# A change to a kernel

A Trainium2 kernel in raw Bass for eight cores. Each change is traced through the code before it is run; then its result is given, and at the end why.

## The inputs

The reference program's inputs, by name, type and shape, before any split over the cores:

~~~text
L0_attn_x: float32 [2, 1024, 128]
L0_attn_W_qkv: float32 [128, 384]
L0_attn_b_qkv: float32 [384]
L0_attn_W_proj: float32 [128, 128]
L0_attn_b_proj: float32 [128]
L0_ffn_gate_w: float32 [128, 16]
L0_ffn_gate_b: float32 [16]
L0_ffn_shared_wg: float32 [128, 64]
L0_ffn_shared_wu: float32 [128, 64]
L0_ffn_shared_wd: float32 [64, 128]
L0_ffn_experts_wg: float32 [16, 128, 64]
L0_ffn_experts_wu: float32 [16, 128, 64]
L0_ffn_experts_wd: float32 [16, 64, 128]
~~~

## The kernel

This version passes the check below. Parts that the changes do not touch are left out, as marked.

~~~python
from contextlib import ExitStack
import numpy as np
from concourse import mybir
F32 = mybir.dt.float32
F32R = mybir.dt.float32r
BF16 = mybir.dt.bfloat16
ALU = mybir.AluOpType
ACT = mybir.ActivationFunctionType
AX_X = mybir.AxisListType.X
CORES = 8
P = 128
B, T, C = 2, 1024, 128
H = 16
DH = C // H
E = 16
I = 64
NCH = E // 2
N = NCH + 1
EPS = 1e-5
SHARING = CORES // B
OWN = T // SHARING
NT = T // P
NI = OWN // P
SLAB = 512
NS = T // SLAB
TPS = SLAB // P
BANK = 512
GH = 4
NG = H // GH
JW = 32
VW = 16
DV = DH + 1
VT = H * VW + JW - VW
COPIES = 4
STAGED = 2
FIXED = COPIES - 1
KEYS = T + OWN
RAW = T + SLAB
AGAIN = SLAB
SEL = 96
SCALE = float(DH) ** -0.5
def slopes():
    start = 2.0 ** (-(2.0 ** -(np.log2(H) - 3)))
    return np.array([start * start ** i for i in range(H)], np.float32)
def two_parts(a):
    a = np.asarray(a, np.float64)
    m, e = np.frexp(a)
    high = np.ldexp(np.round(m * 4096) / 4096, e)
    return [high.astype(np.float32), (a - high).astype(np.float32)]
def order_of(core):
    r = core % SHARING
    own = np.arange(r * OWN, (r + 1) * OWN)
    return np.concatenate([own.reshape(NI, P)[::-1].reshape(-1), np.setdiff1d(np.arange(T), own)])
def key_columns(core):
    pos = order_of(core)
    at = np.concatenate([pos[:SLAB], pos[:OWN], pos[SLAB:]])
    block = np.full(KEYS, NI - 1)
    block[AGAIN:AGAIN + OWN] = 0
    return at, block
def key_column(p, s, i):
    if p == 1:
        return AGAIN + OWN + s * P
    return (AGAIN if s < NI and i == 0 else 0) + s * P
def positions(core):
    sl = slopes().astype(np.float64)
    pos = order_of(core)
    first = pos[:OWN].min()
    at, block = key_columns(core)
# ... lines 69 to 78 left out
        q_all[:, :, :, 2 + n, FIXED] = part
    for n, part in enumerate(two_parts(-sl * since[:, :, None])):
        q_all[:, :, :, 4 + n, FIXED] = part
    return {"q_all": q_all.reshape(P, -1), "k_fixed": k_fixed.reshape(GH * DH, RAW)}
def tables():
    bf = mybir.dt.np(BF16)
    sl = slopes().astype(np.float64)
    d = np.abs(np.arange(P)[:, None] - np.arange(P)[None, :])
    table = -0.5 * sl[None, :, None] * d[:, None, :]
    sel = np.zeros((SEL, NCH, 2, I), bf)
    for e in range(E):
        sel[[e, E + e, 2 * E + e], e // 2, e % 2, :] = 0.5
    return {
        "identity_bf": np.eye(P).astype(bf),
        "select": sel.reshape(SEL, NCH * P),
        "decay": table.reshape(P, -1).astype(np.float32),
        "decay_exp": np.exp(table).reshape(P, -1).astype(np.float32),
    }
EARLY = {"identity": P, "gate_w": E, "gate_b": E}
LATE = {"w_q": C, "w_k": C, "w_v": C, "w_proj": C, "b_q": C, "b_k": 1, "b_v": 1, "b_proj": C}
GU = P + NCH * 2 * P
GU_FIRST, GU_SECOND = P + 2 * P, P + 4 * 2 * P
A_, B_, SHARED_, DOWN_, C_ = range(5)
def lay_out(w):
    early = {"identity": np.eye(P, dtype=np.float32), "gate_w": w["gate_w"], "gate_b": np.tile(w["gate_b"], (P, 1))}
    late = {
        "w_q": w["W_qkv"][:, :C], "w_k": w["W_qkv"][:, C:2 * C], "w_v": w["W_qkv"][:, 2 * C:], "w_proj": w["W_proj"],
        "b_q": np.tile(w["b_qkv"][:C], (P, 1)), "b_k": w["b_qkv"][C:2 * C].reshape(C, 1),
        "b_v": w["b_qkv"][2 * C:].reshape(C, 1), "b_proj": np.tile(w["b_proj"], (P, 1)),
    }
    def chunks(a):
        return a.reshape(NCH, 2, C, I).transpose(2, 0, 1, 3).reshape(C, NCH, P)
    experts = np.stack([chunks(w["experts_wg"]), chunks(w["experts_wu"])], axis=2).reshape(C, NCH * 2 * P)
    return {
        "early": np.concatenate([early[k] for k in EARLY], axis=1),
        "late": np.concatenate([late[k] for k in LATE], axis=1),
        "gate_up": np.concatenate([w["shared_wg"], w["shared_wu"], experts], axis=1),
        "down": np.ascontiguousarray(w["experts_wd"].reshape(NCH, P, C).transpose(1, 0, 2)).reshape(P, NCH * C),
        "shared_down": w["shared_wd"],
    }
def by_partition(tokens):
    return tokens.reshape(-1, P, C).transpose(1, 0, 2).reshape(P, -1)
def columns(array, widths):
    views, at = [], 0
    for width in widths.values():
        views.append(array[:, at:at + width])
        at += width
    return views
def chunk_of(e, ns):
    return e // NCH * N + e % NCH + 1
PARTS2 = ((0, 0), (1, 0), (0, 1))
LINKS = 5
DOWN_LAG = 2
DEPTH2 = 4
RING = 4
HID = 3
SLABS_TILES = GH * NI
PAIR = 2
UNITS = GH * TPS // PAIR
LEAD = 18
TURN_AT = {0: 6, 1: 5, 2: 2, 3: 2}
TURN_LATER = 3
THIRD = 2 * UNITS
SIXTH = 6 * UNITS
ACT_SUMS = 5
SLOTS = 4
DECAYS = 2
LAST = NS * NG
def build_program(nc, d, x_in, x_out):
    with ExitStack() as ctx:
        def sem(name):
            return ctx.enter_context(nc.semaphore(name))
        def sb(name, cols, dt=F32):
            return ctx.enter_context(nc.sbuf_tensor(name, [P, cols], dt))[:, :]
# ... lines 153 to 155 left out
        early, late = sb("early", sum(EARLY.values())), sb("late", sum(LATE.values()))
        ident, gate_w, gate_b = columns(early, EARLY)
        w_q, w_k, w_v, w_proj, b_q, b_k, b_v, b_proj = columns(late, LATE)
        ident_bf = sb("identity_bf", P, BF16)
        select = sb("select", NCH * P, BF16)
        w_gu = [sb(f"w_gate_up_{k}", GU, F32R) for k in ("high", "low")]
        w_dn = [sb(f"w_down_{k}", (NCH + 1) * C, F32R) for k in ("high", "low")]
        w_gate = sb("w_route_parts", 2 * E, F32R)
        half_power = sb("half_power", NT)
# ... lines 165 to 181 left out
        hid_parts = [[sb(f"hidden_{k}{c}", SLAB, F32R) for c in range(RING)] for k in ("high", "low")]
        out_sb = sb("out_sum", SLAB)
# ... lines 184 to 212 left out
        ps = ctx.enter_context(nc.psum_tensor("psum", [P, 8 * BANK], F32))
        bank = [ps[:, b * BANK:(b + 1) * BANK] for b in range(8)]
        gate_ps, up_ps, wt_ps, aux_ps, shared_ps, out_ps = bank[0:2], bank[2:4], bank[4], bank[5], bank[6], bank[7]
        score_ps, acc_ps = bank[2:4], bank[4][:, 0:OWN]
        mx_ps, yt_ps = bank[6][:, 0:OWN], bank[6][:, OWN:2 * OWN]
        def mx_of(G):
            return mx_ps if G > 0 else acc_ps
        def tile_of(b):
            return bank[(0, 1, 7)[b % 3]]
        def score_of(u):
            if u >= SIXTH:
                return bank[(1, 7, 0, 3, 5, 2)[(u - SIXTH) % 6]]
            return bank[(2, 3)[u % 2]] if u < THIRD else bank[(5, 2, 3)[(u - THIRD) % 3]]
        def score_before(u):
            if u >= SIXTH:
                return u - 6
            return u - 2 if u < THIRD else u - 3
        def logits_of(F, s):
            return (wt_ps, aux_ps)[s][:, 0:F.tps * 2 * E].rearrange("p (n k e) -> p n k e", n=F.tps, k=2)
# ... lines 232 to 242 left out
            def __init__(self, nth, nth_low, tile, tiles, bank_, turned, turned_low, loaded=None):
                self.nth, self.nth_low, self.tile, self.tiles, self.loaded = nth, nth_low, tile, tiles, loaded
                cols = slice(tiles.start * P, tiles.stop * P)
                self.ps = bank_[:, 0:len(tiles) * P]
                self.turned = turned[:, cols]
                self.low = None if turned_low is None else turned_low[:, cols]
        stats_s, var_s, eps_s, rstd_s, xn_s, xn_ps_s, xt_s, xt_low_s = (
            sem(f"norm_{k}") for k in ("stats", "var", "eps", "rstd", "xn", "turned", "xt", "xt_low"))
        class Ffn:
            def __init__(self, name, ns, width, norms):
                self.ns, self.width, self.norms, self.tps = ns, width, norms, width // P
                self.tiles = [slice(s * self.tps, (s + 1) * self.tps) for s in range(ns)]
                self.cols = [slice(s * width, (s + 1) * width) for s in range(ns)]
                (self.logits_s, self.z_s, self.tanh_s, self.link_s, self.chosen_s, self.split_s, self.parts_s,
                 self.wt_ps_s, self.wt_s, self.gate_s, self.silu_s, self.up_s, self.gated_s, self.w_s, self.hid_s,
                 self.high_s, self.low_s, self.down_s, self.sum_s, self.turned_s, self.half_s, self.x_s) = (
                    sem(f"{name}_{k}") for k in (
                        "logits", "z", "tanh", "link", "chosen", "split", "parts", "wt_psum", "wt", "gate", "silu",
                        "up", "gated", "weights", "hidden", "hidden_high", "hidden_low", "down", "sum", "turned",
                        "half", "x_new"))
        def tiles_of(s):
            return range(s * TPS, (s + 1) * TPS)
# ... lines 265 to 267 left out
        ffn1, ffn2 = Ffn("ffn1", NS, SLAB, norm1), Ffn("ffn2", 1, OWN, [norm3])
# ... lines 269 to 285 left out
        store_s = sem("store")
        def piece(raw, w, at, size, rows=P):
            return raw, w[0][0:rows, at:at + size], w[1][0:rows, at:at + size]
        PIECES = [piece(raw_gu[:, 0:GU_FIRST], w_gu, 0, GU_FIRST),
# ... lines 290 to 292 left out
        def rows_of_head(j):
            return slice(j * JW, (j + 1) * JW)
        def exps_of(w):
            return PAIR * (w + 1)
        def gate_of(F, e):
            return gate_ps[e % 2] if F is ffn1 else bank[e % DEPTH2][:, 0:OWN]
        def up_of(F, e):
            return up_ps[e % 2] if F is ffn1 else bank[e % DEPTH2][:, OWN:2 * OWN]
        def weights_of(F, e):
            return wt_ps if F is ffn1 else (wt_ps, aux_ps)[e % 2][:, 0:OWN]
        def rows_of(c):
            return slice(0, I) if c == 0 else slice(0, P)
        def weights_low(eng, n):
            raw, high, low = PIECES[n]
            eng.wait_ge(high_s[n], 1)
            eng.tensor_tensor(low, raw, high.bitcast(F32), ALU.subtract).then_inc(low_s[n], 1)
        def split_weights(eng, F, s):
            t = F.tiles[s]
            w, p, r = wts[:, t], wts_parts[:, t], sig[:, t, 0:E]
            eng.wait_ge(F.chosen_s, s + 1)
            scale = inv[:, t].unsqueeze(2).to_broadcast([P, F.tps, E])
            eng.tensor_tensor(p[:, :, 0], w, scale, ALU.mult)
            eng.tensor_tensor(r, w, scale, ALU.mult).then_inc(F.split_s, 1)
            eng.wait_ge(F.split_s, 2 * s + 1)
            eng.tensor_tensor(p[:, :, 1], r, p[:, :, 0], ALU.subtract)
            eng.tensor_tensor(w, r, p[:, :, 0], ALU.subtract).then_inc(F.split_s, 1)
            eng.wait_ge(F.split_s, 2 * s + 2)
            eng.tensor_tensor(p[:, :, 2], w, p[:, :, 1], ALU.subtract).then_inc(F.parts_s, 1)
        def split_hidden(eng, F, n, done):
            rows = rows_of(n % N)
            eng.wait_ge(F.high_s, n + 1)
            eng.tensor_tensor(hid_parts[1][n % RING][rows, 0:F.width], hid[n % HID][rows, 0:F.width],
                              hid_parts[0][n % RING][rows, 0:F.width].bitcast(F32), ALU.subtract).then_inc(done, 1)
        with nc.Block() as block:
            @block.sync
            def _(sp):
                def load_decay(g):
                    at = g % DECAYS * GH
                    sp.dma_start(decay[:, at:at + GH, 2 * P:3 * P],
                                 d["decay"].rearrange("p (h t) -> p h t", h=H)[:, g * GH:(g + 1) * GH]
                                 ).then_inc(decay_s[g % DECAYS], 16)
                def load_rows(s, g, copy, part):
                    times = 2 if s == 0 else 1
                    rows = raw_rows[copy::COPIES, g % STAGED, s * T:s * T + times * SLAB]
                    source = k_parts[part][g * JW:(g + 1) * JW].unsqueeze(1).to_broadcast([JW, times, SLAB])
                    sp.dma_start(rows.rearrange("p (n t) -> p n t", n=times), source).then_inc(rows_s[s][g], 16)
                def load_group(s, g):
                    if g >= STAGED:
                        sp.wait_ge(rows_done_s[s], g - STAGED + 1)
                    for copy in range(FIXED):
                        part = 0 if copy < 2 else 1
                        sp.wait_ge((k_high_s, k_low_s)[part], s + 1)
                        load_rows(s, g, copy, part)
                sp.dma_start(x[:, 0:TPS], x_in[:, 0:TPS]).then_inc(x_in_s[0], 16)
                sp.dma_start(raw_gu[:, 0:GU_FIRST], d["gate_up"][:, 0:GU_FIRST]).then_inc(raw_s[A_], 16)
                sp.dma_start(raw_gu[:, GU_FIRST:GU_SECOND],
                             d["gate_up"][:, GU_FIRST:GU_SECOND]).then_inc(raw_s[B_], 16)
                sp.dma_start(x[:, TPS:], x_in[:, TPS:]).then_inc(x_in_s[1], 16)
                sp.dma_start(ident_bf, d["identity_bf"]).then_inc(ident_bf_s, 16)
                sp.dma_start(select[0:SEL], d["select"]).then_inc(select_s, 16)
                sp.dma_start(raw_sd, d["shared_down"]).then_inc(raw_s[SHARED_], 16)
                sp.dma_start(raw_dn, d["down"]).then_inc(raw_s[DOWN_], 16)
                sp.dma_start(raw_gu[:, GU_SECOND:], d["gate_up"][:, GU_SECOND:]).then_inc(raw_s[C_], 16)
                sp.dma_start(late, d["late"]).then_inc(late_s, 16)
                sp.dma_start(q_all, d["q_all"]).then_inc(rows_init_s, 16)
                sp.dma_start(raw_rows[FIXED::COPIES],
                             d["k_fixed"].unsqueeze(1).to_broadcast([GH * DH, STAGED, RAW])).then_inc(rows_init_s, 16)
                sp.dma_start(decay_exp, d["decay_exp"].rearrange("p (h t) -> p h t", h=H)).then_inc(decay_exp_s, 16)
                sp.wait_ge(zeros_s, 4)
                for g in range(DECAYS):
                    load_decay(g)
                for g in range(NG):
                    load_group(0, g)
                for g in range(DECAYS):
                    sp.wait_ge(tile_free_s, (g + 1) * SLABS_TILES)
                    load_decay(g + DECAYS)
                for g in range(NG):
                    load_group(1, g)
                sp.wait_ge(ffn2.x_s, 1)
                sp.dma_start(x_out, x[:, 0:NI]).then_inc(store_s, 16)
                sp.wait_ge(store_s, 16)
            @block.gpsimd
            def _(pool):
                def inverse_deviation(L):
                    t = slice(L.tiles.start, L.tiles.stop)
                    pool.wait_ge(eps_s, L.nth + 1)
                    pool.tensor_tensor(rstd[:, t], var_eps[:, t], half_power[:, t], ALU.pow).then_inc(rstd_s, 1)
                def minus_mean(L):
                    t = slice(L.tiles.start, L.tiles.stop)
                    pool.wait_ge(rstd_s, L.nth + 1)
                    pool.tensor_tensor(shift[:, t], negated[:, t], rstd[:, t], ALU.mult).then_inc(shift_s, 1)
                def split_query():
                    q = q_all.rearrange("p (t c) -> p t c", c=COPIES)
                    pool.wait_ge(q_full_s, 1)
                    pool.wait_ge(rows_init_s, 32)
                    pool.tensor_copy(q[:, :, 0:3:2].bitcast(F32R),
                                     q_full.unsqueeze(2).to_broadcast([P, OWN, 2])).then_inc(q_high_s, 1)
                    pool.wait_ge(q_high_s, 1)
                    pool.tensor_tensor(q[:, :, 1], q_full, q[:, :, 0], ALU.subtract).then_inc(q_low_s, 1)
                def round_rows(s, g):
                    cols = slice(0, SLAB + OWN) if s == 0 else slice(SLAB + OWN, KEYS)
                    size = cols.stop - cols.start
                    pool.wait_ge(rows_init_s, 32)
                    pool.wait_ge(rows_s[s][g], 16 * FIXED)
                    pool.tensor_copy(k_rows[:, g, cols],
                                     raw_rows[:, g % STAGED, s * T:s * T + size]).then_inc(rows_done_s[s], 1)
                def heads_of(g, done, before):
                    for j in range(GH):
                        rows = rows_of_head(j)
                        pool.wait_ge(done, before + j)
                        pool.tensor_copy(q_heads[rows, g, j], q_turned[rows, g]).then_inc(done, 1)
                def plain_heads():
                    pool.wait_ge(q_copied_s, 1)
                    heads_of(1, q_heads_s, 0)
                    pool.wait_ge(q_heads_s, GH)
                def heads_less_top(G):
                    pool.wait_ge(top_copied_s, G + 1)
                    heads_of(G % NG, top_rows_s, G * GH)
                    pool.wait_ge(top_rows_s, (G + 1) * GH)
                def split_maxima(G):
                    p, g = divmod(G, NG)
                    if p == 0:
                        pool.wait_ge(tile_free_s, (G + 1) * SLABS_TILES)
                    else:
                        pool.wait_ge(merged_s, G - NG + 1)
                    heads = q_blocks[:, :, g].rearrange("p i (j r) -> p i j r", j=GH)
                    high, low = heads[:, :, :, FIXED], heads[:, :, :, COPIES + FIXED]
                    tops = top[:, G * SLABS_TILES:(G + 1) * SLABS_TILES].rearrange("p (j i) -> p i j", j=GH)
                    pool.tensor_copy(high.bitcast(F32R), tops).then_inc(top_link_s, 1)
                    pool.wait_ge(top_link_s, G + 1)
                    pool.tensor_tensor(low, tops, high, ALU.subtract).then_inc(top_parts_s, 1)
                def own_tile(g, s):
                    w = g * TPS + s
                    pool.wait_ge(exp_s, exps_of(w))
                    block_ = probs[:, w % SLOTS, :, s * P:(s + 1) * P]
                    pool.tensor_tensor(block_, block_, decay_exp[:, g * GH:(g + 1) * GH], ALU.mult).then_inc(decayed_s, 1)
                def delta(g):
                    b0, b1 = (slice(n * SLABS_TILES, (n + 1) * SLABS_TILES) for n in (g, NG + g))
                    pool.wait_ge(merged_s, g + 1)
                    pool.tensor_tensor(factor[:, b0], top[:, b0], top[:, b1], ALU.subtract).then_inc(delta_s, 1)
                def zeros(n):
                    quarter = DECAYS * GH * (P + SLAB) // 4
                    pool.memset(decay_all[:, n * quarter:(n + 1) * quarter], 0.0).then_inc(zeros_s, 1)
                def scale_first(g):
                    pool.wait_ge(factor_s, g + 1)
                    pool.wait_ge(y_read_s, g + 1)
                    f = factor[:, g * SLABS_TILES:(g + 1) * SLABS_TILES].rearrange("p (j i) -> p i j", j=GH)
                    pool.tensor_tensor(y_first[:, g], y_first[:, g], f.unsqueeze(3).to_broadcast([P, NI, GH, DV]),
                                       ALU.mult).then_inc(scaled_s, 1)
# ... lines 442 to 490 left out
                for G in range(LAST):
                    p, g = divmod(G, NG)
                    if G >= 2 and G + 1 < LAST:
                        split_maxima(G + 1)
                    if G == 2:
# ... lines 496 to 512 left out
                    if p == 1:
                        scale_first(g)
                    if G + 1 >= NG and G + 1 < LAST:
                        delta(G + 1 - NG)
                inverse_deviation(norm3)
                for n in range(N - 1):
                    split_hidden(pool, ffn2, n, ffn2.low_s)
            @block.scalar
            def _(act):
                def weights_high(n):
                    raw, high, _ = PIECES[n]
                    act.wait_ge(raw_s[n], 16)
                    act.activation(high, raw, ACT.Copy).then_inc(high_s[n], 1)
                def turned(L):
                    act.wait_ge(xn_ps_s, L.nth + 1)
                    act.activation(L.turned, L.ps, ACT.Copy).then_inc(xt_s, 1)
                def normalise(L, k):
                    act.wait_ge(shift_s, L.nth)
                    for n in L.tiles[k:k + 1]:
                        act.activation(x_n[:, n], x[:, n], ACT.Identity, bias=shift[:, n:n + 1],
                                       scale=rstd[:, n:n + 1]).then_inc(xn_s, 1)
                def tanh(F, s):
                    act.wait_ge(F.z_s, s + 1)
                    act.activation(wts[:, F.tiles[s]], wts[:, F.tiles[s]], ACT.Tanh, scale=0.5).then_inc(F.tanh_s, 1)
                def weights_out(F, s):
                    act.wait_ge(F.wt_ps_s, s + 1)
                    act.wait_ge(wt_zero_s, 1)
                    act.activation(wT[0:3 * E, F.cols[s]],
                                   aux_ps[0:3 * E].bitcast(BF16)[:, F.cols[s]], ACT.Copy).then_inc(F.wt_s, 1)
                def silu_of(F, n):
                    s, c = divmod(n, N)
                    rows = rows_of(c)
                    gate = shared_ps[rows, 0:F.width] if c == 0 else gate_of(F, n - s - 1)
                    if F is ffn2 and c > 0:
                        act.wait_ge(F.up_s, n)
                    else:
                        act.wait_ge(F.gate_s, n + 1)
                    if n >= HID:
                        act.wait_ge(F.hid_s, n - HID + 1)
                    act.activation(silu[n % HID][rows, 0:F.width], gate, ACT.Silu).then_inc(F.silu_s, 1)
                def hidden_high(F, n):
                    rows = rows_of(n % N)
                    if n >= RING:
                        act.wait_ge(F.down_s, n - RING + 1)
                    act.wait_ge(F.hid_s, n + 1)
                    act.activation(hid_parts[0][n % RING][rows, 0:F.width], hid[n % HID][rows, 0:F.width],
                                   ACT.Copy).then_inc(F.high_s, 1)
                def sum_out(F, s):
                    act.wait_ge(F.down_s, (s + 1) * N)
                    if s > 0:
                        act.wait_ge(F.turned_s, s)
                    act.activation(out_sb[:, 0:F.width], out_ps[:, 0:F.width], ACT.Copy).then_inc(F.sum_s, 1)
                def keys_high(s):
                    act.wait_ge(k_ps_s, s + 1)
                    if s > 0:
                        for g in range(NG):
                            act.wait_ge(rows_s[0][g], 16 * FIXED)
                    act.activation(k_parts[0].bitcast(F32R), aux_ps, ACT.Identity, bias=b_k).then_inc(k_high_s, 1)
                def first_heads():
                    act.wait_ge(q_zeros_s, NG)
                    act.wait_ge(q_turned_s, 1)
                    for j in range(2):
                        rows = rows_of_head(j)
                        act.activation(q_heads[rows, 0, j], score_ps[0][rows, 0:OWN], ACT.Copy).then_inc(first_act_s, 1)
                def query_out():
                    act.wait_ge(first_dve_s, 2)
                    act.activation(q_turned[:, 1], score_ps[0][:, OWN:2 * OWN], ACT.Copy).then_inc(q_copied_s, 1)
                def later_heads(g):
                    act.wait_ge(q_turned_s, 2)
                    for j in range(GH):
                        rows = rows_of_head(j)
                        act.activation(q_heads[rows, g, j], score_ps[1][rows, (g - 2) * OWN:(g - 1) * OWN],
                                       ACT.Copy).then_inc(later_heads_s, 1)
                def values(s):
                    act.wait_ge(v_s, s + 1)
                    act.wait_ge(v_ones_s, 1)
                    act.activation(v_heads[:, s * TPS:(s + 1) * TPS, :, 0:DH],
                                   aux_ps.rearrange("p (t h k) -> p t h k", t=TPS, h=H), ACT.Copy).then_inc(v_done_s, 1)
                def maxima(G):
                    act.wait_ge(top_turned_s, G + 1)
                    if G == 1:
                        act.wait_ge(q_heads_s, GH)
                    elif G >= NG:
                        act.wait_ge(top_rows_s, (G - NG + 1) * GH)
                    act.activation(q_turned[:, G % NG], mx_of(G), ACT.Copy).then_inc(top_copied_s, 1)
                def exp(u):
                    w, pair = divmod(u, PAIR)
                    if w >= SLOTS:
                        act.wait_ge(pv_s, w - SLOTS + 1)
                    act.wait_ge(score_s, u + 1)
                    act.activation(probs[:, w % SLOTS, 2 * pair:2 * pair + 2],
                                   score_of(u).rearrange("p (j t) -> p j t", j=2), ACT.Exp).then_inc(exp_s, 1)
                def sums(G):
                    act.wait_ge(pv_s, (G + 1) * TPS)
                    if G >= 2:
                        act.wait_ge(y_turned_s, G - 1)
                    act.activation(y_sb[:, G % 2], acc_ps, ACT.Copy).then_inc(y_s, 1)
                def factors(g):
                    act.wait_ge(delta_s, g + 1)
                    b = slice(g * SLABS_TILES, (g + 1) * SLABS_TILES)
                    act.activation(factor[:, b], factor[:, b], ACT.Exp).then_inc(factor_s, 1)
# ... lines 614 to 630 left out
                for n in range(NS * N):
# ... lines 632 to 641 left out
                    if n == 10:
                        sum_out(ffn1, 0)
                    if n == 12:
                        for k in range(TPS):
# ... lines 646 to 652 left out
                query_out()
                sum_out(ffn1, 1)
                later_heads(2)
                values(0)
# ... lines 657 to 659 left out
                for G in range(LAST):
                    for k in range(UNITS):
# ... lines 662 to 668 left out
                            keys_high(1)
                        if u == 10:
                            values(1)
                        if k == 4 and 0 < G <= ACT_SUMS:
                            sums(G - 1)
                        if k == TURN_AT.get(G, TURN_LATER) and G + 1 < LAST:
                            maxima(G + 1)
                        if k == 1 and G >= NG:
                            factors(G - NG)
                act.activation(small[:, 1:2], small[:, 0:1], ACT.Silu)
                act.wait_ge(proj_turned_s, 1)
                act.activation(yT, gate_ps[0][:, 0:OWN], ACT.Identity, bias=b_v).then_inc(proj_yt_s, 1)
                turned(norm3)
                tanh(ffn2, 0)
                for n in range(HID):
                    silu_of(ffn2, n)
                weights_out(ffn2, 0)
                for n in range(N):
                    if n > 0 and n + 2 < N:
                        silu_of(ffn2, n + 2)
                    hidden_high(ffn2, n)
                sum_out(ffn2, 0)
            @block.vector
            def _(dve):
                def moments(L):
                    tile_stats(L)
                    mean_var(L)
                    t = slice(L.tiles.start, L.tiles.stop)
                    dve.wait_ge(var_s, L.nth + 1)
                    if L in norm2 or L is norm1[1]:
                        dve.tensor_scalar(negated[:, t], mv[:, t, 0], -1.0, None, ALU.mult)
                    dve.tensor_scalar(var_eps[:, t], mv[:, t, 1], EPS, None, ALU.add).then_inc(eps_s, 1)
                def tile_stats(L):
                    if L.loaded is not None:
                        dve.wait_ge(L.loaded, 16)
                    for n in L.tiles:
                        ins = dve.bn_stats(stats[:, 6 * n:6 * (n + 1)], x[:, n])
                    ins.then_inc(stats_s, 1)
                def mean_var(L):
                    dve.wait_ge(stats_s, L.nth + 1)
                    for n in L.tiles:
                        ins = dve.bn_aggr(mv[:, n], stats[:, 6 * n:6 * (n + 1)])
                    ins.then_inc(var_s, 1)
                def normalise(L):
                    dve.wait_ge(rstd_s, L.nth + 1)
                    for n in L.tiles:
                        dve.tensor_scalar(x_n[:, n], x[:, n], mv[:, n, 0:1], rstd[:, n:n + 1],
                                          ALU.subtract, ALU.mult).then_inc(xn_s, 1)
                def turned_low(L):
                    dve.wait_ge(xt_s, L.nth + 1)
                    dve.tensor_tensor(L.low, L.ps, L.turned.bitcast(F32), ALU.subtract).then_inc(xt_low_s, 1)
                def logits(F, s):
                    w, ps_ = wts[:, F.tiles[s]], logits_of(F, s)
                    dve.wait_ge(F.logits_s, s + 1)
                    dve.tensor_tensor(w, ps_[:, :, 1], gate_b.unsqueeze(1).to_broadcast([P, F.tps, E]),
                                      ALU.add).then_inc(F.link_s, 1)
                    dve.wait_ge(F.link_s, LINKS * s + 1)
                    dve.tensor_tensor(w, w, ps_[:, :, 0], ALU.add).then_inc(F.z_s, 1)
# ... lines 727 to 743 left out
                def gated_of(F, n):
                    s, c = divmod(n, N)
                    e = n - s - 1
                    dve.wait_ge(F.silu_s, n + 1)
                    dve.wait_ge(F.up_s, e + 1)
                    if e >= 2:
                        dve.wait_ge(F.hid_s, chunk_of(e - 2, F.ns) + 1)
                    dve.tensor_tensor(gated[e % 2][:, 0:F.width], silu[n % HID][:, 0:F.width], up_of(F, e),
                                      ALU.mult).then_inc(F.gated_s, 1)
                def hidden_of(F, n):
                    s, c = divmod(n, N)
                    rows, e = rows_of(c), n - s - 1
                    to = hid[n % HID][rows, 0:F.width]
                    if n >= HID:
                        dve.wait_ge(F.low_s, n - HID + 1)
                    if c == 0:
                        dve.wait_ge(F.silu_s, n + 1)
                        dve.scalar_tensor_tensor(to, silu[n % HID][rows, 0:F.width], 0.5, shared_ps[I:2 * I, 0:F.width],
                                                 ALU.mult, ALU.mult).then_inc(F.hid_s, 1)
                        return
                    dve.wait_ge(F.gated_s, e + 1)
                    dve.wait_ge(F.w_s, e + 1)
                    dve.tensor_tensor(to, gated[e % 2][:, 0:F.width], weights_of(F, e), ALU.mult).then_inc(F.hid_s, 1)
                def chunk(F, n):
                    if n % N > 0:
                        gated_of(F, n)
                    hidden_of(F, n)
                def half_normal(F, s):
                    t = F.tiles[s]
                    dve.scalar_tensor_tensor(x[:, t], x_n[:, t], 0.5, x[:, t],
                                             ALU.mult, ALU.add).then_inc(F.half_s, 1)
                def update(F, s):
                    dve.wait_ge(F.half_s, s + 1)
                    dve.wait_ge(F.turned_s, s + 1)
                    t = F.tiles[s]
                    dve.tensor_tensor(x[:, t], shared_ps[:, 0:F.width].rearrange("p (n c) -> p n c", n=F.tps), x[:, t],
                                      ALU.add).then_inc(F.x_s, 1)
                def keys_low(s):
                    high, low = k_parts
                    dve.wait_ge(k_high_s, s + 1)
                    dve.scalar_tensor_tensor(low, aux_ps, b_k, high, ALU.add,
                                             ALU.subtract).then_inc(k_low_s, 1)
                def query():
                    dve.wait_ge(q_ps_s, 1)
                    dve.wait_ge(scaled_q_s, 1)
                    dve.tensor_tensor(q_full.rearrange("p (i c) -> p i c", i=NI),
                                      shared_ps[:, 0:OWN].rearrange("p (i c) -> p i c", i=NI),
                                      b_q.unsqueeze(1).to_broadcast([P, NI, C]), ALU.add).then_inc(q_full_s, 1)
                def first_heads():
                    dve.wait_ge(q_zeros_s, NG)
                    dve.wait_ge(q_turned_s, 1)
                    for j in range(2, GH):
                        rows = rows_of_head(j)
                        dve.tensor_copy(q_heads[rows, 0, j], score_ps[0][rows, 0:OWN]).then_inc(first_dve_s, 1)
                def tile(b):
                    G, r = divmod(b, SLABS_TILES)
                    p, g = divmod(G, NG)
# ... lines 801 to 812 left out
                def merge(G):
                    b0, b1 = (slice(n * SLABS_TILES, (n + 1) * SLABS_TILES) for n in (G - NG, G))
                    dve.wait_ge(tile_free_s, b1.stop)
                    dve.scalar_tensor_tensor(top[:, b1], top[:, b1], 0.0, top[:, b0],
                                             ALU.max, ALU.add).then_inc(merged_s, 1)
# ... lines 818 to 910 left out
            def _(pe):
                def turn(L):
                    for k, n in enumerate(L.tiles):
                        pe.wait_ge(xn_s, L.tile + k + 1)
                        ins = pe.transpose(L.ps[:, k * P:(k + 1) * P], x_n[:, n], ident)
                    ins.then_inc(xn_ps_s, 1)
                def logits(F, s):
                    pe.wait_ge(xt_low_s, F.norms[s].nth_low + 1)
                    to = logits_of(F, s)
                    for k in range(F.tps):
                        cols = slice((s * F.tps + k) * P, (s * F.tps + k + 1) * P)
                        pe.matmul(to[:, k].rearrange("p w e -> p (w e)"), xT[0][:, cols], w_gate, start=True,
                                  stop=False, skip_group_check=True)
                        ins = pe.matmul(to[:, k, 0], xT[1][:, cols], w_gate[:, 0:E], start=False, stop=True,
                                        skip_group_check=True)
                    ins.then_inc(F.logits_s, 1)
                def turn_weights(F, s):
                    pe.wait_ge(F.parts_s, s + 1)
                    if s > 0:
                        pe.wait_ge(F.wt_s, s)
                    for n in range(F.tiles[s].start, F.tiles[s].stop):
                        ins = pe.transpose(aux_ps[0:3 * E].bitcast(BF16)[:, n * P:(n + 1) * P],
                                           wts_parts[:, n].rearrange("p k e -> p (k e)"), ident_bf)
                    ins.then_inc(F.wt_ps_s, 1)
                def product(F, out, at, s):
                    for k, (a, b) in enumerate(PARTS2):
                        ins = pe.matmul(out, w_gu[a][:, at:at + P], xT[b][:, F.cols[s]], start=(k == 0), stop=(k == 2))
                    return ins
                def gate_up(F, n):
                    s, c = divmod(n, N)
                    e = n - s - 1
                    if F is ffn1 and n == 0:
                        pe.wait_ge(low_s[A_], 1)
                    if c == 0:
                        if s > 0:
                            pe.wait_ge(F.hid_s, (s - 1) * N + 1)
                        product(F, shared_ps[:, 0:F.width], 0, s).then_inc(F.gate_s, 1)
                        return
                    at = P + (c - 1) * 2 * P
                    if F is ffn1 and s == 0 and at == GU_FIRST:
                        pe.wait_ge(low_s[B_], 1)
                    if F is ffn1 and s == 0 and at == GU_SECOND:
                        pe.wait_ge(low_s[C_], 1)
                    depth = 2 if F is ffn1 else DEPTH2
                    if F is ffn2:
                        if e >= depth:
                            pe.wait_ge(F.gated_s, e - depth + 1)
                        product(F, gate_of(F, e), at, s)
                        product(F, up_of(F, e), at + P, s).then_inc(F.up_s, 1)
                        return
                    if e >= depth:
                        pe.wait_ge(F.silu_s, chunk_of(e - 2, F.ns) + 1)
                    product(F, gate_of(F, e), at, s).then_inc(F.gate_s, 1)
                    if e >= depth:
                        pe.wait_ge(F.gated_s, e - 1)
                    product(F, up_of(F, e), at + P, s).then_inc(F.up_s, 1)
                def weights(F, n):
                    s, c = divmod(n, N)
                    e = n - s - 1
                    if c == 0:
                        return
                    if c == 1:
                        pe.wait_ge(F.wt_s, s + 1)
                    if e == 0:
                        pe.wait_ge(F.z_s, 1)
                    back = 1 if F is ffn1 else 2
                    if e >= back:
                        pe.wait_ge(F.hid_s, chunk_of(e - back, F.ns) + 1)
                    pe.matmul(weights_of(F, e), select[0:SEL, (c - 1) * P:c * P], wT[0:SEL, F.cols[s]],
                              start=True, stop=True).then_inc(F.w_s, 1)
                def down(F, n):
                    s, c = divmod(n, N)
                    rows, at = rows_of(c), (NCH if c == 0 else c - 1) * C
                    if c == 0 and s > 0:
                        pe.wait_ge(F.sum_s, s)
                    if n == 0:
                        pe.wait_ge(low_s[SHARED_], 1)
                    if n == 1:
                        pe.wait_ge(low_s[DOWN_], 1)
                    pe.wait_ge(F.high_s, n + 1)
                    for k, (a, b) in enumerate(PARTS2):
                        if b == 1 and n == F.ns * N - 1:
                            pe.wait_ge(last_hidden_low_s, (ffn1, ffn2).index(F) + 1)
                        elif b == 1:
                            pe.wait_ge(F.low_s, n + 1)
                        ins = pe.matmul(out_ps[:, 0:F.width], w_dn[a][rows, at:at + C],
                                        hid_parts[b][n % RING][rows, 0:F.width],
                                        start=(c == 0 and k == 0), stop=(c == NCH and k == 2), skip_group_check=True)
                    ins.then_inc(F.down_s, 1)
                def turn_sum(F, s):
                    pe.wait_ge(F.sum_s, s + 1)
                    if s > 0:
                        pe.wait_ge(F.x_s, s)
                    pe.wait_ge(F.hid_s, min((s + 1) * N, (F.ns - 1) * N) + 1)
                    if F is ffn1 and s == NS - 1:
                        pe.wait_ge(q_full_s, 1)
                    for k in range(F.tps):
                        ins = pe.transpose(shared_ps[:, k * P:(k + 1) * P], out_sb[:, k * P:(k + 1) * P], ident)
                    ins.then_inc(F.turned_s, 1)
                def keep_clock(bank_, times):
                    for _ in range(times):
                        pe.matmul(bank_, w_gu[0][:, 0:P], xT[0][:, T - SLAB:], start=True, stop=True)
                def start_clock(times):
                    for _ in range(times):
                        pe.matmul(score_ps[1], wT[:, 0:P], wT[:, 0:SLAB], start=True, stop=True)
                def keep_warm(times):
                    for _ in range(times):
                        pe.matmul(out_ps, w_gu[0][:, 0:P], xT[0][:, 0:SLAB], start=True, stop=True)
                def chunks(F, before=lambda n: None, beside=lambda n: None, last=lambda n: None):
                    for n in range(F.ns * N):
                        before(n)
                        depth = 2 if F is ffn1 else DEPTH2
                        if F is ffn2 and n + 1 < N:
                            weights(F, n + 1)
                        if 0 < n < F.ns * N - depth:
                            gate_up(F, n + depth)
                        if F is ffn1 and n + 1 < NS * N:
                            weights(F, n + 1)
                        beside(n)
                        for m in (n - DOWN_LAG, n - DOWN_LAG + 1) if n % N == 0 else (n - DOWN_LAG,):
                            if n >= DOWN_LAG and (n - DOWN_LAG) % N != N - 1:
                                down(F, m)
                    for n in range(F.ns * N - DOWN_LAG, F.ns * N):
                        last(n)
                        down(F, n)
                def keys(s):
                    pe.matmul(aux_ps, w_k, xT2[:, s * SLAB:(s + 1) * SLAB], start=True, stop=True).then_inc(k_ps_s, 1)
                def query():
                    for i in range(NI):
                        ins = pe.matmul(shared_ps[:, i * P:(i + 1) * P], xT2[:, i * P:(i + 1) * P], w_q,
                                        start=True, stop=True)
                    ins.then_inc(q_ps_s, 1)
                def turn_query(n):
                    if n == NS * N - 2:
                        pe.wait_ge(q_low_s, 1)
                        pe.wait_ge(ffn1.gated_s, NS * NCH)
                        for half in range(2):
                            for k in range(2 * NI):
                                g, i = 2 * half + k // NI, k % NI
                                ins = pe.transpose(score_ps[half][:, k * P:(k + 1) * P], q_blocks[:, i, g], ident)
                            ins.then_inc(q_turned_s, 1)
                    else:
                        pe.wait_ge(k_low_s, 1)
                        values(0)
                def values(s):
                    for n in range(TPS):
                        at = (s * TPS + n) * P
                        ins = pe.matmul(aux_ps[:, n * P:(n + 1) * P], xT2[:, at:at + P], w_v, start=True, stop=True)
                    ins.then_inc(v_s, 1)
                def before(n):
                    if n == 11:
                        turn_sum(ffn1, 0)
                    if n == 13:
                        pe.wait_ge(ffn1.wt_s, NS)
                        turn(norm2[0])
# ... lines 1066 to 1079 left out
                def tile(b):
# ... lines 1081 to 1098 left out
                    pe.matmul(tile_of(b), q_heads[:, g, j, i * P:(i + 1) * P],
                              k_rows[:, g, at:at + SLAB], start=True, stop=True).then_inc(tile_s, 1)
                def turn_maxima(G):
                    if G == 1:
                        pe.wait_ge(ffn1.x_s, NS)
                    if G > 0:
                        pe.wait_ge(top_copied_s, G)
                    if G > 2:
                        pe.wait_ge(y_read_s, G - 2)
                    pe.wait_ge(top_parts_s, G + 1)
                    for i in range(NI):
                        ins = pe.transpose(mx_of(G)[:, i * P:(i + 1) * P], q_blocks[:, i, G % NG], ident)
                    ins.then_inc(top_turned_s, 1)
# ... lines 1112 to 1161 left out
                def turn_sums(G):
                    pe.wait_ge(y_s, G + 1)
                    pe.wait_ge(top_copied_s, min(G + 3, LAST))
                    if G > 0:
                        pe.wait_ge(y_read_s, G)
                    for i in range(NI):
                        ins = pe.transpose(yt_ps[:, i * P:(i + 1) * P], y_sb[:, G % 2, i * P:(i + 1) * P], ident)
                    ins.then_inc(y_turned_s, 1)
# ... lines 1170 to 1189 left out
                keep_warm(3)
                chunks(ffn1, before, beside, turn_query)
                pe.wait_ge(ffn1.hid_s, NS * N)
                tile(0)
                tile(1)
                turn_sum(ffn1, 1)
                for b in range(2, 11):
                    tile(b)
# ... lines 1198 to 1202 left out
                for G in range(LAST):
                    for k in range(UNITS):
# ... lines 1205 to 1219 left out
                        if u == 10:
                            pe.wait_ge(k_low_s, NS)
                            values(1)
                        if k == TURN_AT.get(G, TURN_LATER) and G + 1 < LAST:
                            turn_maxima(G + 1)
                        if k % 4 == 3 and 3 < u < LAST * UNITS - 1:
                            pv(u // 2 - 3)
                            pv(u // 2 - 2)
                        if u == LAST * UNITS - 3:
                            pv(LAST * TPS - 4)
                        if u == LAST * UNITS - 1:
                            pv(LAST * TPS - 3)
                        if k == 6 and G > 0:
                            turn_sums(G - 1)
                for w in range(LAST * TPS - 2, LAST * TPS):
                    pv(w)
                turn_sums(LAST - 1)
                pe.wait_ge(exp_s, LAST * UNITS)
                keep_clock(score_ps[1], 4)
                pe.wait_ge(y_out_s, NG)
                for i in range(NI):
                    ins = pe.transpose(gate_ps[0][:, i * P:(i + 1) * P], y[:, i], ident)
                ins.then_inc(proj_turned_s, 1)
                pe.wait_ge(proj_yt_s, 1)
                for i in range(NI):
                    ins = pe.matmul(gate_ps[1][:, i * P:(i + 1) * P], yT[:, i * P:(i + 1) * P], w_proj,
                                    start=True, stop=True)
                ins.then_inc(proj_s, 1)
                keep_clock(out_ps, 10)
                turn(norm3)
                keep_clock(out_ps, 4)
                logits(ffn2, 0)
                gate_up(ffn2, 0)
                pe.wait_ge(x_proj_s, 1)
                for n in range(1, DEPTH2 + 1):
                    gate_up(ffn2, n)
                turn_weights(ffn2, 0)
                chunks(ffn2)
                turn_sum(ffn2, 0)
WEIGHTS = {"W_qkv": "L0_attn_W_qkv", "b_qkv": "L0_attn_b_qkv", "W_proj": "L0_attn_W_proj", "b_proj": "L0_attn_b_proj",
           "gate_w": "L0_ffn_gate_w", "gate_b": "L0_ffn_gate_b", "shared_wg": "L0_ffn_shared_wg",
           "shared_wu": "L0_ffn_shared_wu", "shared_wd": "L0_ffn_shared_wd", "experts_wg": "L0_ffn_experts_wg",
           "experts_wu": "L0_ffn_experts_wu", "experts_wd": "L0_ffn_experts_wd"}
def build(nc, shapes):
    d = {key: nc.dram_tensor(name, shape, dt, kind="ExternalInput").ap() for key, name, shape, dt in shapes}
    out = nc.dram_tensor("out_0_dram", (P, NI * C), F32, kind="ExternalOutput").ap()
    tiled = "p (n c) -> p n c"
    build_program(nc, d, d["x"].rearrange(tiled, c=C), out.rearrange(tiled, c=C))
def kernel(**inputs):
    import concourse.bacc as bacc
    from concourse.bass_utils import run_bass_kernel_spmd
    x = np.asarray(inputs["L0_attn_x"])
    shared = {**tables(), **lay_out({key: np.asarray(inputs[name]) for key, name in WEIGHTS.items()})}
    in_maps, shapes = [], []
    for core in range(CORES):
        own = {"x": by_partition(x[core // SHARING][order_of(core)]), **positions(core), **shared}
        in_maps.append({f"in_{k}_dram": np.ascontiguousarray(a) for k, a in own.items()})
        shapes = [(k, f"in_{k}_dram", a.shape, mybir.dt.from_np(a.dtype)) for k, a in own.items()]
    nc = bacc.Bacc("TRN2", target_bir_lowering=False, num_devices=1)
    build(nc, shapes)
    r = run_bass_kernel_spmd(nc, in_maps, core_ids=list(range(CORES)))
    out = np.empty((B, T, C), np.float32)
    for core in range(CORES):
# ... lines 1283 to 1286 left out
~~~

## The check

Each version is built for the chip and then run in the instruction-level simulator with its race detector on. The run must end, and the outputs must be finite and agree with the reference within bounds. A version can fail by a data race, a semaphore race, a deadlock, NaN or inf, wrong values, a read of memory that it has not written, or a refusal by the build. The simulator fills memory that was never written with NaN and refuses most reads of bytes that still belong to an earlier tile.

## Change 1, to the kernel above

~~~diff
--- before.py
+++ after.py
@@ -97,6 +97,7 @@
 EARLY = {"identity": P, "gate_w": E, "gate_b": E}
 LATE = {"w_q": C, "w_k": C, "w_v": C, "w_proj": C, "b_q": C, "b_k": 1, "b_v": 1, "b_proj": C}
 GU = P + NCH * 2 * P
+TOKEN = 3
 GU_FIRST, GU_SECOND = P + 2 * P, P + 4 * 2 * P
 A_, B_, SHARED_, DOWN_, C_ = range(5)
 def lay_out(w):
@@ -558,7 +559,7 @@
                     act.activation(hid_parts[0][n % RING][rows, 0:F.width], hid[n % HID][rows, 0:F.width],
                                    ACT.Copy).then_inc(F.high_s, 1)
                 def sum_out(F, s):
-                    act.wait_ge(F.down_s, (s + 1) * N)
+                    act.wait_ge(F.down_s, (s + 1) * N if F is ffn1 else N - TOKEN)
                     if s > 0:
                         act.wait_ge(F.turned_s, s)
                     act.activation(out_sb[:, 0:F.width], out_ps[:, 0:F.width], ACT.Copy).then_inc(F.sum_s, 1)
@@ -687,7 +688,8 @@
                     if n > 0 and n + 2 < N:
                         silu_of(ffn2, n + 2)
                     hidden_high(ffn2, n)
-                sum_out(ffn2, 0)
+                    if n == N - TOKEN:
+                        sum_out(ffn2, 0)
             @block.vector
             def _(dve):
                 def moments(L):
@@ -776,7 +778,8 @@
                     dve.wait_ge(F.half_s, s + 1)
                     dve.wait_ge(F.turned_s, s + 1)
                     t = F.tiles[s]
-                    dve.tensor_tensor(x[:, t], shared_ps[:, 0:F.width].rearrange("p (n c) -> p n c", n=F.tps), x[:, t],
+                    total = shared_ps[:, 0:F.width] if F is ffn1 else out_ps[:, OWN:2 * OWN]
+                    dve.tensor_tensor(x[:, t], total.rearrange("p (n c) -> p n c", n=F.tps), x[:, t],
                                       ALU.add).then_inc(F.x_s, 1)
                 def keys_low(s):
                     high, low = k_parts
@@ -988,15 +991,31 @@
                     if n == 1:
                         pe.wait_ge(low_s[DOWN_], 1)
                     pe.wait_ge(F.high_s, n + 1)
+                    by_token = F is ffn2 and n >= N - TOKEN
                     for k, (a, b) in enumerate(PARTS2):
                         if b == 1 and n == F.ns * N - 1:
                             pe.wait_ge(last_hidden_low_s, (ffn1, ffn2).index(F) + 1)
                         elif b == 1:
                             pe.wait_ge(F.low_s, n + 1)
+                        if by_token:
+                            for i in range(NI):
+                                ins = pe.matmul(out_ps[:, OWN + i * P:OWN + (i + 1) * P],
+                                                hid_parts[b][n % RING][rows, i * P:(i + 1) * P],
+                                                w_dn[a][rows, at:at + C], start=(n == N - TOKEN and k == 0 and i == 0),
+                                                stop=(n == N - 1 and k == 2 and i == NI - 1), skip_group_check=True)
+                            continue
                         ins = pe.matmul(out_ps[:, 0:F.width], w_dn[a][rows, at:at + C],
                                         hid_parts[b][n % RING][rows, 0:F.width],
-                                        start=(c == 0 and k == 0), stop=(c == NCH and k == 2), skip_group_check=True)
-                    ins.then_inc(F.down_s, 1)
+                                        start=(c == 0 and k == 0),
+                                        stop=(c == (NCH if F is ffn1 else NCH - TOKEN) and k == 2),
+                                        skip_group_check=True)
+                    ins.then_inc(F.turned_s if by_token and n == N - 1 else F.down_s, 1)
+                def add_sum(n):
+                    if n == N - TOKEN + 1:
+                        pe.wait_ge(ffn2.sum_s, 1)
+                        for i in range(NI):
+                            pe.matmul(out_ps[:, OWN + i * P:OWN + (i + 1) * P], out_sb[:, i * P:(i + 1) * P], ident,
+                                      start=False, stop=False, skip_group_check=True)
                 def turn_sum(F, s):
                     pe.wait_ge(F.sum_s, s + 1)
                     if s > 0:
@@ -1254,8 +1273,7 @@
                 for n in range(1, DEPTH2 + 1):
                     gate_up(ffn2, n)
                 turn_weights(ffn2, 0)
-                chunks(ffn2)
-                turn_sum(ffn2, 0)
+                chunks(ffn2, last=add_sum)
 WEIGHTS = {"W_qkv": "L0_attn_W_qkv", "b_qkv": "L0_attn_b_qkv", "W_proj": "L0_attn_W_proj", "b_proj": "L0_attn_b_proj",
            "gate_w": "L0_ffn_gate_w", "gate_b": "L0_ffn_gate_b", "shared_wg": "L0_ffn_shared_wg",
            "shared_wu": "L0_ffn_shared_wu", "shared_wd": "L0_ffn_shared_wd", "experts_wg": "L0_ffn_experts_wg",
~~~

### Trace

1. The diff, hunk by hunk.
- `TOKEN = 3` is a new constant. N = 9, NCH = 8 and NI = 2 (OWN = 256), so N - TOKEN = 6.
- `sum_out`: for ffn2 the wait on `down_s` becomes 6. It reads `out_ps[:, 0:256]` (bank 7) and writes `out_sb`.
- Scalar loop: `sum_out(ffn2, 0)` moves from after the loop to after `hidden_high(ffn2, 6)`.
- `update`: for ffn2 the operand becomes `out_ps[:, 256:512]` instead of `shared_ps`.
- `down`: chunks 6, 7 and 8 of ffn2 write `out_ps[:, 256:512]` token-major. Chunk 8 increments `turned_s`.
- `add_sum`: before `down(7)`, it adds `out_sb` transposed through `ident`.
- Tail: `chunks(ffn2, last=add_sum)`, with `turn_sum(ffn2, 0)` removed.

2. The PE order in ffn2. `chunks` has ns * N = 9 trips. Trips 0 and 1 run no `down`, trip 2 runs `down(0)`, trip 5 runs `down(3)`, trip 8 runs `down(6)`. The closing loop runs `last(7)`, `down(7)`, `last(8)`, `down(8)`. `add_sum(7)` matches N - TOKEN + 1 = 7 and runs; `add_sum(8)` does nothing. `down_s` goes 1..6 for chunks 0..5, then 7 and 8 for chunks 6 and 7. `turned_s` becomes 1 after chunk 8.

3. Can the counts deadlock? `sum_out` waits for `down_s` 6, which `down(5)` supplies. `down(5)` needs `high_s` 6 and `low_s` 6, and `hidden_high(5)` stands ahead of `sum_out` on ScalarE. `hidden_high(7)` and `hidden_high(8)` follow `sum_out` and need `down_s` 4 and 5, already passed. `add_sum` waits for `sum_s` 1, which depends on nothing later on PE. The printed ffn2 waits never ask for `down_s` 9. No cycle appears in the printed lines.

4. Are the new matmuls legal and of the right shape? The stationary operand is `hid_parts[b][n % RING][rows, i * P:(i + 1) * P]`, [128 hidden, 128 tokens]. The moving operand is `w_dn[a][rows, at:at + C]`, [128 hidden, 128 channels]. Both are F32R in SBUF, and `rows_of(c)` is all 128 rows for c = 6, 7, 8. The output is [token, channel], with `at` = 5*128, 6*128 and 7*128. PARTS2 gives (0,0), (1,0), (0,1), so the same three products are kept with their roles exchanged. The `b == 1` waits stand before their matmuls. `add_sum` computes `out_sb[:, tokens].T @ ident`, both F32, giving [token, channel]. Shapes and dtypes are consistent.

5. Do the accumulation bits work? `down(0)` starts the first group and `down(5)`, c = 5 = NCH - TOKEN, stops it. `down(6)` has `start` only at k = 0, i = 0. As the Trainium skill (PSUM) states, that clears the written-bits of the whole 2 KiB bank over the written quadrants, but not the data. The i = 1 half then finds its bits clear and overwrites; k = 1 and 2 add in both halves. The first group's sum in columns 0..255 survives as data, and no later matmul adds to those columns. `add_sum`, with `start=False`, adds onto set bits. The arithmetic is right: chunks 0..5 through `out_sb`, 6..8 directly.

6. Is `out_sb` ready and intact? `add_sum` waits for `ffn2.sum_s` 1, incremented by the `activation` that writes it. Its earlier ffn1 content was read by `turn_sum(ffn1, 1)`, long before on PE; `down(5)` follows that on PE and gates the new write. This access is ordered.

7. Does dropping `turn_sum(ffn2, 0)` lose a needed wait? It held waits on `sum_s` and `hid_s`, the latter protecting `shared_ps`. `shared_ps` is no longer written here, and the `sum_s` wait lives on in `add_sum`. `update` waits for `turned_s` 1, which comes with the last matmul of `down(8)`. MATMULs complete in program order, so all of columns 256..511 are final and PE has left bank 7. The VectorE read is ordered.

8. Is the ScalarE read of bank 7 kept apart from PE? `sum_out` reads `out_ps[:, 0:256]` in all partitions. `down(6)` writes `out_ps[:, 256:512]`. Both are in `bank[7]` (512 fp32 columns), in all four quadrants. The bytes are disjoint, but the Trainium skill (PSUM) says that a different address in the same bank × quadrant still collides: two engines there at once raise the error and the reader can get wrong data.

9. What could order the two? `down(6)` waits for `pe.wait_ge(F.high_s, n + 1)`, i.e. 7, from `hidden_high(6)`, and for `low_s` 7, from GpSimd. Both can come before `sum_out` starts: `hidden_high(6)` is the instruction ahead of it. The wait for `sum_s` stands only in `add_sum`, before `down(7)`, so after all six matmuls of `down(6)`. In the other direction, `sum_out` waits for `down_s` 6, which is `down(5)` and not `down(6)`. The waits for GpSimd and VectorE in between do not mention `sum_s`. Neither access is ordered before the other.

10. Would they meet in time? When `down(5)` has finished before `hidden_high(6)` completes, that completion releases both the k = 0 matmuls of `down(6)` on PE and the 256-column read on ScalarE. When `down(5)` is the later one, its completion releases `sum_out` while PE goes straight into `down(6)`. Either way they overlap closely. Before the change the read followed `down(8)`, and nothing on PE wrote bank 7 after it.

11. Is there any different quadrant to separate them? The ScalarE operand is `out_ps[:, 0:F.width]` and the matmul output has 128 token rows, so every quadrant is shared. `add_sum`, `down(7)` and `down(8)` are safe behind `sum_s`. The hazard is exactly `down(6)` against `sum_out`.

12. Weighing. Counts, shapes, accumulation bits and the final read hold. The one fault is the unordered PE write and ScalarE read in bank 7, present on every schedule because no semaphore joins them. Wrong numbers would be only its consequence. The forecast is a PSUM bank conflict reported as a data race.

Verdict before the run: it fails with a data race (chance of passing: 9 in 100).

### Result

The version failed with a data race.

~~~text
PsumBankConflict: PSUM bank conflict (core 0): Activation READ(psum) and the earlier PE WRITE(psum) both use PSUM bank 7, partitions 0-31, and nothing orders them: the earlier instruction is PE instruction #701 and engine Activation is only synchronized with PE instructions through #697.
Prior Instruction I-2644 :  PE Matmult out=[dt.float32@psum_set+3968:[[4096, 128], [1, 128]]] in=[dt.float32r@w_down_low_set+640:[[1152, 128], [1, 128]], dt.float32r@hidden_high2_set+128:[[512, 128], [1, 128]]] start_tensor_calc=False stop_tensor_calc=False tile_size=(128, 128) tile_position=(0, 0) 
Current Instruction I-901 : ACT Activation wait:S[ffn2_down]>=6 out=[dt.float32@out_sum_set:[[512, 128], [1, 256]]] in=[dt.float32@psum_set+3584:[[4096, 128], [1, 256]], 0, 1, 0] func=ActivationFunctionType.Copy  update:S[ffn2_sum]++1
~~~

## Trying a fix

Steps 8 to 11 found it: PE #701 writes psum column 3968, the i = 1, k = 1 product of `down(6)`; `ffn2_down` 6 orders I-901, reading from 3584, only after #697. Moving the token-major sum to idle bank 6 cures it; an earlier `sum_s` wait would stall `down(6)`.

~~~diff
--- before.py
+++ after.py
@@ -779,6 +779,5 @@
                     dve.wait_ge(F.turned_s, s + 1)
                     t = F.tiles[s]
-                    total = shared_ps[:, 0:F.width] if F is ffn1 else out_ps[:, OWN:2 * OWN]
-                    dve.tensor_tensor(x[:, t], total.rearrange("p (n c) -> p n c", n=F.tps), x[:, t],
+                    dve.tensor_tensor(x[:, t], shared_ps[:, 0:F.width].rearrange("p (n c) -> p n c", n=F.tps), x[:, t],
                                       ALU.add).then_inc(F.x_s, 1)
                 def keys_low(s):
@@ -1000,5 +999,5 @@
                         if by_token:
                             for i in range(NI):
-                                ins = pe.matmul(out_ps[:, OWN + i * P:OWN + (i + 1) * P],
+                                ins = pe.matmul(shared_ps[:, i * P:(i + 1) * P],
                                                 hid_parts[b][n % RING][rows, i * P:(i + 1) * P],
                                                 w_dn[a][rows, at:at + C], start=(n == N - TOKEN and k == 0 and i == 0),
@@ -1015,5 +1014,5 @@
                         pe.wait_ge(ffn2.sum_s, 1)
                         for i in range(NI):
-                            pe.matmul(out_ps[:, OWN + i * P:OWN + (i + 1) * P], out_sb[:, i * P:(i + 1) * P], ident,
+                            pe.matmul(shared_ps[:, i * P:(i + 1) * P], out_sb[:, i * P:(i + 1) * P], ident,
                                       start=False, stop=False, skip_group_check=True)
                 def turn_sum(F, s):
~~~

PE leaves bank 7 at `down(5)`, so `sum_out` reads it alone. Bank 6 last held the shared gate and up products; `high_s` 7 follows `hid_s` 7, hence both their readers, before `down(6)` starts. Its first matmul clears the bank's bits, so stale products are overwritten. `update` still waits for `turned_s`. No count changes. The remaining risk is a left-out line that uses bank 6 late or waits for `down_s` 9. Chance of passing: 91 in 100.

The patched version passed the check.

The pass confirms that `sum_out` and `down(6)`, still unordered, no longer share a bank, and that the outputs agree with the token-major sum in bank 6; the patched version was not run on a chip. The patch cures the fault and adds no wait, so `down(6)` may still run beside `sum_out`. It gives up only the use of bank 7 for the second sum. A wait for `ffn2.sum_s` before `down(6)` would also order the two, at the price of that overlap.

## Why change 1 failed

The rule that decides the case is in the message and in the Trainium skill (PSUM): two engines must not use one bank × quadrant together, disjoint bytes included. Before the change, `sum_out` waited for `down_s` 9, after PE's last write of bank 7, and `turn_sum` wrote another bank.

A chip is exposed too: an overlap there raises `PSUM_COLLISION` and can corrupt the read (not run).

The trace in hindsight. The forecast before the first run was right. Step 9 decided it, with step 8 giving the bank rule.

Step 10 names too few matmuls when it says that the completion releases "the k = 0 matmuls of `down(6)` on PE". Only `b == 1` waits for `low_s`, and PARTS2 has that at k = 2 alone, so four matmuls (k = 0 and k = 1) are released. The reported write is one at k = 1. "Either way they overlap closely" in the same step is a timing guess; the message shows only missing order.

The pass of the patched version supports steps 3 to 6 on counts, layout and the written-bits of the token-major group in the simulator. It does not test step 5's claim that the first group's sum survives a `start` in its own bank, because there the two groups are in different banks. The trace named no second fault, and the patched version showed none.

To carry over. When a PSUM read is moved ahead of later matmuls, check those matmuls by bank and quadrant, not by columns: those into a bank and quadrant being read must be ordered after the read, directly or through other waits, or before it, or go to another bank or quadrant.
